# A change to a kernel

A Trainium2 kernel in raw Bass. Each change is traced through the code before it is run; then its result is given, and at the end why.

## The inputs

From the reference program:

~~~python
kernel_name = 'mk_rec_standalone_d1_rec_r8_0dc4d7'
~~~

The reference program's inputs, by name, type and shape:

~~~text
r_x_idx: int32 [2048, 26]
L0_rec_embed_table: float32 [26, 12500, 16]
L0_rec_w1_table: float32 [26, 12500]
L0_rec_w1_bias: float32 [1]
L0_rec_mlp_w1: float32 [416, 400]
L0_rec_mlp_b1: float32 [400]
L0_rec_mlp_w2: float32 [400, 400]
L0_rec_mlp_b2: float32 [400]
L0_rec_mlp_w3: float32 [400, 1]
L0_rec_mlp_b3: float32 [1]
L0_rec_cin_w0: float32 [128, 26, 26]
L0_rec_cin_w1: float32 [128, 128, 26]
L0_rec_cin_w2: float32 [128, 128, 26]
L0_rec_lin_w: float32 [384, 1]
L0_rec_lin_b: float32 [1]
~~~

## The kernel

This version passes the check below. Parts that the changes do not touch are left out, as marked.

~~~python
from contextlib import ExitStack
import numpy as np
import concourse.bass as bass
# ... lines 4 to 9 stand in the diff
AX = mybir.AxisListType
P = 128
BANK = 512
QUAD = BANK // P
GROUPS = (9, 9, 8)
LOOKS = 4
FIRST_LOOK = 3
LEAD = 2
EARLY = 18
COLS = 98
WIDE = 26
SHARES = 4
def look_tables():
    rows = np.arange(P)[:, None] + P * np.arange(SHARES)[None, :]
    return rows.astype(np.float32), np.broadcast_to(np.arange(WIDE, dtype=np.float32), (P, WIDE))
# ... lines 25 to 69 left out
def deepfm_cin_kernel(nc, x_idx, rows, w1_bias, mlp_w1, mlp_b1, mlp_w2, mlp_b2, mlp_w3, mlp_b3,
                      cin_w0, cin_w1, cin_w2, lin_w, lin_b, out):
    N, F = x_idx.shape
    R = rows.shape[1]
    D = R - 1
    V = rows.shape[0] // F
    K = cin_w0.shape[0]
    H = mlp_w1.shape[1]
    T = N // P
    HALF = F // 2
    N1, N2, N3 = GROUPS
    F2, F3 = N1, N1 + N2
    NW = sum(n * (n + 1) // 2 for n in GROUPS)
    ROW1 = NW
    NROW = NW + 1
    ORD = [N1 * N1, N2 * N2, N3 * N3]
    X12, X13, X23 = N1 * N2, N1 * N3, N2 * N3
    NX_ = X12 + X13 + X23
    WO = [0, ORD[0], ORD[0] + ORD[1]]
    XO = sum(ORD)
    LINO = XO + NX_
    NCOL = LINO + F
    NC = 3
    LIN = 96
    CK = [P, P, LIN + F]
    NQ = 4
    NU = NQ * NC
    NX = 2
    NPROD = NX + NU
    RING = 3
    C8 = D // 2
    XR = 2 * F
    ONE = XR
    LO = 64
    XK = LO + XR
    HR = H - 3 * P
    REST = LO + HR + 1
    HALF_P = P // 2
    LAST = V - COLS * (P - 1)
    YCOL = BANK - T
    assert COLS * P >= V > COLS * (P - 1) and WIDE * SHARES >= COLS and WIDE * R <= YCOL and K * F <= 2 * COLS * R
    assert K == P and XR < LO and NROW < P and NX_ - P - 1 == LIN and D == 16 and N % P == 0 and F == sum(GROUPS) and X12 <= P
    with ExitStack() as ctx:
        def sb(name, shape, dt=F32):
            return ctx.enter_context(nc.sbuf_tensor(name, shape, dt))
        def psum(name):
            return ctx.enter_context(nc.psum_tensor(name, [P, BANK], F32))
        def sem(name):
            return ctx.enter_context(nc.semaphore(name))
# ... lines 119 to 131 left out
        EMB = 3
        emb = [sb(f"emb{t}", [P, F, R]) for t in range(EMB)]
        by_pos = sb("by_pos", [P, D, F])
        xt = [sb(f"xt{b}", [P, C8, P], F32R) for b in range(2)]
# ... lines 136 to 139 left out
        left = room_a[:, 0:2 * BANK].rearrange("p (q n) -> p q n", q=2)
        folded = room_a[:, 2 * BANK:2 * BANK + P]
        sums = sb("sums", [P, 3 * BANK])
        acc = [sums[:, q * BANK:(q + 1) * BANK] for q in range(2)]
        prod_sum = sums[:, 2 * BANK:3 * BANK]
# ... lines 145 to 160 left out
        LW = COLS * R
        w1_space = sb("w1_space", [P, 2 * LW])
        w1 = w1_space[:, 0:K * F].rearrange("p (k f) -> p k f", f=F)
        m1_space = sb("m1_space", [P, 2 * LW])
        m1_raw = m1_space[:, 0:C8 * H].rearrange("p (c h) -> p c h", h=H)
# ... lines 166 to 170 left out
        look_v = sb("look_v", [P, T, LOOKS])
        look_row = sb("look_row", [P, T, LOOKS])
        look_col = sb("look_col", [P, T, LOOKS])
# ... lines 174 to 182 stand in the diff
        m_lin2 = sb("m_lin2", [P, F + 1])
        b_a = room_a[:, F * F:].rearrange("p (f g) -> p f g", g=F + 1)
# ... lines 185 to 200 stand in the diff
        by_row = sb("by_row", [P, 6, P])
        zw_hi = sb("zw_hi", [P, NC, P], F32R)
        zw_lo = sb("zw_lo", [P, NC, P], F32R)
        zt_hi = sb("zt_hi", [P, 2, LO + XR + LO], F32R)
        zt_lo = sb("zt_lo", [P, 2, LO + XR + LO], F32R)
        m1_hi = sb("m1_hi", [P, C8, H], F32R)
        m1_lo = sb("m1_lo", [P, C8 // 2, H], F32R)
        x_two = sb("x_two", [P, C8 // 2, P], F32R)
        m2_raw = w2_space[:, 0:4 * H].rearrange("p (c h) -> p c h", h=H)
# ... lines 210 to 224 left out
        y = sb("y", [P, T])
        ones = sb("ones", [P, 1])
# ... lines 227 to 233 stand in the diff
        ps_mlp = psum("ps_mlp")
        ps_y = psum("ps_y")
        idx0_in, idx_in, ix_step, ix_ready = sem("idx0_in"), sem("idx_in"), sem("ix_step"), sem("ix_ready")
        base_ready, tables_in, pick_in = sem("base_ready"), sem("tables_in"), sem("pick_in")
# ... lines 238 to 244 stand in the diff
        t_copied = sem("t_copied")
        y_blocks, yl_block, s_blocks = sem("y_blocks"), sem("yl_block"), sem("s_blocks")
        y_copied, y_stored = sem("y_copied"), [sem(f"y_stored{n}") for n in range(7)]
# ... lines 248 to 252 left out
        zt_hi_ready, zt_lo_ready = sem("zt_hi_ready"), sem("zt_lo_ready")
        m1_hi_ready, m2_hi_ready = sem("m1_hi_ready"), sem("m2_hi_ready")
        m1_lo_ready, m2_lo_ready, bias_ready = sem("m1_lo_ready"), sem("m2_lo_ready"), sem("bias_ready")
        look_zeroed, look_in, look_step = sem("look_zeroed"), [sem(f"look_in{i}") for i in range(LOOKS)], sem("look_step")
# ... lines 257 to 260 left out
        look_masked, looked = sem("look_masked"), sem("looked")
        gathered = [sem(f"gathered{t}") for t in range(T)]
        gathered_late = sem("gathered_late")
        by_pos_ready = sem("by_pos_ready")
# ... lines 265 to 269 left out
        quad_done, q_bank_free = sem("quad_done"), sem("q_bank_free")
        third_done, prod_ready, y_done = sem("third_done"), sem("prod_ready"), sem("y_done")
        tri_prod, tri_added, prod_added, folds = sem("tri_prod"), sem("tri_added"), sem("prod_added"), sem("folds")
# ... lines 273 to 275 left out
        h2_done, mlp_done, row_sums = sem("h2_done"), sem("mlp_done"), sem("row_sums")
# ... lines 277 to 283 left out
        def looks(t):
# ... lines 285 to 298 stand in the diff
            name, g, c0, col, ab, n_b, n_c, n_d = BLOCKS[n]
            n_a, here = GROUPS[g], {"y12": y12, "y13": y13, "y23": y23}[name]
            run = n_c * n_d
            order = [[run, n_a], [n_a * run, n_b]] if ab else [[run, n_b * n_a]]
            eng.dma_start(bass.AP(y_dram[n].tensor, y_dram[n].offset, order + [[1, run]]),
                          here[:, c0:c0 + run]).then_inc(y_stored[n], 16)
        def move(eng, n):
            name, g, c0, col, ab, n_b, n_c, n_d = BLOCKS[n]
            n_a = GROUPS[g]
            eng.wait_ge(y_stored[n], 16)
# ... lines 309 to 311 left out
        def move_lin(eng, g, col, n, row, offset, st_a):
            n_a = GROUPS[g]
# ... lines 314 to 323 stand in the diff
            sp.dma_start(idx_raw[:, 0:1, :], by_tile[:, 0:1, :]).then_inc(idx0_in, 16)
            sp.dma_start(idx_raw[:, 1:T, :], by_tile[:, 1:T, :]).then_inc(idx_in, 16)
            for h in range(2):
                ls = slice(HALF_P * h, HALF_P * (h + 1))
                sp.dma_start(w2[0:HALF_P, ls], cin_w2[0:HALF_P, ls]).then_inc(w2_in[h], 16)
            sp.wait_ge(w2_in[0], 16 * 2)
# ... lines 330 to 343 stand in the diff
            sp.wait_ge(moved_zeroed, 1)
            move(sp, 0)
            move(sp, 1)
            sp.wait_ge(y_stored[6], 16)
# ... lines 348 to 357 left out
            sp.wait_ge(look_zeroed, 1)
            for i in range(LOOKS):
                if i == 2:
                    sp.wait_ge(m2_zeroed, 1)
                    sp.dma_start(m2_raw[:, 0:3, :], mlp_w2[0:3 * P, :].rearrange("(c k) h -> k c h", k=P)).then_inc(m2_in, 16)
                    for r in (0, 32, LO):
                        sp.dma_start(m2_raw[r:r + HR, 3, :], mlp_w2[3 * P:H, :]).then_inc(m2_in, 16)
# ... lines 365 to 370 stand in the diff
                        "(p c) r -> p (c r)", c=COLS)).then_inc(look_in[i], 16)
# ... lines 372 to 383 stand in the diff
            sp.wait_ge(out_stored, 16)
# ... lines 385 to 401 left out
        def across(mat, g, h, width, swapped=False):
# ... lines 403 to 408 left out
        def _(act):
# ... lines 410 to 412 left out
            for h in range(2):
                ls = slice(HALF_P * h, HALF_P * (h + 1))
                act.dma_start(w2[HALF_P:P, ls], cin_w2[HALF_P:P, ls]).then_inc(w2_in[h], 16)
            act.wait_ge(w2_in[0], 16 * 2)
            for h in range(2):
                ls = slice(HALF_P * h, HALF_P * (h + 1))
# ... lines 419 to 437 stand in the diff
                               within(w0, g, F), ACT.Copy).then_inc(ap_ready, 1)
            def sum_first(t):
                act.activation(first_all[:], emb[t % EMB][:, :, D], ACT.Copy,
                               accum_out=first[:, t:t + 1]).then_inc(row_sums, 1)
            def copy_last_early():
                act.wait_ge(gathered[T - 1], 16 * EARLY)
                act.wait_ge(looked, look_no(T - 1, LOOKS))
                for fs in (slice(0, EARLY), slice(F - LOOKS, F)):
                    act.activation(by_pos[:, :, fs], emb[(T - 1) % EMB][:, fs, 0:D].rearrange("p f d -> p d f"), ACT.Copy)
            def copy_last_late():
                fs = slice(EARLY, F - LOOKS)
# ... lines 449 to 462 stand in the diff
                act.activation(xt[t % 2][0:XR, 4 * h:4 * h + 4, :], ps, ACT.Copy).then_inc(hi_ready, 1)
            def x_pairs(t):
                act.activation(x_two[0:XR], xt[t % 2][0:XR, 0:C8:2, :].bitcast(F32), ACT.Copy)
                act.activation(x_two[LO:XK], xt[t % 2][0:XR, 1:C8:2, :].bitcast(F32), ACT.Copy).then_inc(x_two_ready, 1)
            def x_full(t, h):
                act.wait_ge(lo_ready, x_no(t, h) + 1)
                act.activation(x32[t % 2][LO * h:LO * h + XR],
                               ps_s[x_no(t, h) % RING][0:XR, :].rearrange("p (c n) -> p c n", c=4),
                               ACT.Copy).then_inc(x32_ready, 1)
            def square(t, u):
                q, c = divmod(u, NC)
                ps, k = ps_s[s_no(t, u) % RING], (P, P, LIN)[c]
                act.wait_ge(filled, s_no(t, u) + 1)
                act.activation(z_hi[0:k, c, :], ps[0:k, :], ACT.Square)
                if c == 2:
                    act.activation(z_hi[LIN:LIN + F, c, :], ps[LIN:LIN + F, :], ACT.Copy)
                if c == 0:
                    if NQ * t + q >= 2:
                        act.wait_ge(prod_ready, NQ * t + q - 1)
                    act.activation(left[0:k, q % 2, :], ps[0:k, :], ACT.Square)
                act.activation(ps[0:k, :], ps[0:k, :], ACT.Square).then_inc(hi_ready, 1)
# ... lines 484 to 491 left out
            def hidden1_high(t):
                act.wait_ge(h1t_done, t + 1)
                act.activation(h1t_rest[:], ps_mlp[0:REST, 3 * P:BANK], ACT.Copy)
                act.activation(h1t_hi[:], ps_mlp[:, 0:3 * P].rearrange("p (c n) -> p c n", c=3),
                               ACT.Copy).then_inc(h1t_hi_ready, 1)
            def look_high(i):
                act.wait_ge(look_in[i], 48)
                act.activation(look_hi[i][:], look_raw[i][:], ACT.Copy).then_inc(look_hi_ready, 1)
            def second_high():
                act.wait_ge(m2_in, 16 * 6)
                act.activation(m2_hi[:], m2_raw[:, 0:3, :], ACT.Copy).then_inc(m2_hi_ready, 1)
# ... lines 503 to 510 stand in the diff
                        copy_last_late()
# ... lines 512 to 517 left out
                    if u == 7:
# ... lines 519 to 528 stand in the diff
                sum_first(t)
            act.wait_ge(b_done, 1)
            for h in range(2):
                act.activation(b_a[:, HALF * h:HALF * (h + 1), :],
                               ps_q[h][:, 0:HALF * (F + 1)].rearrange("p (f g) -> p f g", g=F + 1),
                               ACT.Copy).then_inc(b_copied, 1)
# ... lines 535 to 542 left out
            act.activation(y13, ps_y[0:X13, 0:X13 + X23], ACT.Copy).then_inc(y_copied, 1)
            act.activation(y23, ps_y[0:X23, X13 + X23:X13 + 2 * X23], ACT.Copy).then_inc(y_copied, 1)
            act.wait_ge(yl_block, 1)
            act.activation(yl, ps_s[2][0:F, 0:2 * NX_], ACT.Copy).then_inc(y_copied, 1)
            act.wait_ge(y_copied, 4)
            act.dma_start(yl_dram, yl).then_inc(y_stored[6], 16)
# ... lines 549 to 555 stand in the diff
            act.wait_ge(y_stored[6], 16)
            move_lin(act, 1, 0, N1, F2, NX_, N1)
            move_lin(act, 1, F3, N3, F2, X12 + X13, N3)
            move(act, 4)
            move_lin(act, 2, 0, N1, F3, NX_ + X12, N1)
            move_lin(act, 2, F2, N2, F3, NX_ + X12 + X13, N2)
            x_high(0, 0)
# ... lines 563 to 570 stand in the diff
                act.activation(by_row[0:k, n, 0:w], by_row_ps(n)[0:k, 0:w], ACT.Copy).then_inc(by_row_copied, 1)
            for c, k in ((1, P), (2, LIN)):
                act.activation(zw_hi[0:k, c, 0:NROW], by_row_ps(c + 3)[0:k, 0:NROW], ACT.Copy,
                               scale=0.5).then_inc(zw_hi_ready, 1)
            act.wait_ge(t_step, 2)
            act.wait_ge(const_ready, CONSTS)
# ... lines 577 to 594 left out
        def _(dve):
# ... lines 596 to 629 left out
            dve.scalar_tensor_tensor(look_key[:], look_share[:], float(P), look_row[:], ALU.mult,
# ... lines 631 to 660 stand in the diff
                                  across(w0, g, h, F), across(w0, g, h, F, True), ALU.add).then_inc(ap_ready, 1)
# ... lines 662 to 674 left out
            def times_left(t, q):
                dve.wait_ge(quad_done, NQ * t + q + 1)
                ps = ps_q[q % 2][0:NROW, :]
                dve.tensor_tensor(ps if q else acc[0][0:NROW, :], ps, left[0:NROW, q % 2, :],
                                  ALU.mult).then_inc(prod_ready, 1)
                if q == 0:
                    dve.nop().then_inc(q_bank_free, 1)
            def sum_of(q):
                return acc[q % 2] if q < NQ - 1 else prod_sum
            def add_product(t, q):
                dve.wait_ge(prod_ready, NQ * t + q + 1)
                if q == 3:
                    dve.wait_ge(tri_added, t + 1)
                    dve.wait_ge(q_bank_free, NQ * t + q)
                    if t:
                        dve.wait_ge(folds, t)
                dve.tensor_tensor(sum_of(q)[0:NROW, :], ps_q[q % 2][0:NROW, :], acc[(q - 1) % 2][0:NROW, :],
                                  ALU.add).then_inc(q_bank_free, 1)
# ... lines 693 to 701 left out
            def fold(t):
                dve.wait_ge(q_bank_free, NQ * t + NQ)
                if t:
                    dve.wait_ge(y_done, t)
                dve.tensor_reduce(folded[0:NROW, :], prod_sum[0:NROW, :].rearrange("p (j n) -> p n j", j=QUAD), AX.X,
                                  ALU.add).then_inc(folds, 1)
# ... lines 708 to 713 left out
            def hidden2(t):
                dve.wait_ge(h2_done, t + 1)
                dve.scalar_tensor_tensor(h2w3, ps_mlp[:, 0:H], 0.0, w3_all[:], ALU.max, ALU.mult,
                                         accum_out=mlp_out[:, t:t + 1]).then_inc(mlp_done, 1)
            def tile(t):
                for u in range(NC, NU):
# ... lines 720 to 731 left out
                    if looks(t + LEAD):
                        if u in PICKED:
# ... lines 734 to 739 stand in the diff
                times_third(t - 1)
                add_third(t - 1)
                add_product(t - 1, NQ - 1)
# ... lines 743 to 746 left out
                for u in range(NC):
# ... lines 748 to 759 stand in the diff
                fold(t - 1)
                hidden2(t - 1)
                z_low(t, 2)
            def second_low():
                dve.wait_ge(m2_hi_ready, 2)
                dve.tensor_tensor(m2_lo[:], m2_raw[:, 0:3, :], m2_hi[:].bitcast(F32), ALU.subtract).then_inc(m2_lo_ready, 1)
# ... lines 766 to 771 left out
            def keys_to_one_hot(t, i):
                if i == 0:
                    dve.wait_ge(keys_in[t % 2], 16 * ((t - FIRST_LOOK) // 2 + 1))
                n = look_no(t, i)
                if n >= 2:
                    dve.wait_ge(rows_out, n - 1)
                dve.tensor_tensor(one_hot[n % 2][:], key_row[t % 2][:, i:i + 1, :].to_broadcast([P, SHARES, P]),
                                  share_row.unsqueeze(2).to_broadcast([P, SHARES, P]),
                                  ALU.is_equal).then_inc(one_hot_ready, 1)
            def pick_row(t, i):
                n = look_no(t, i)
                dve.wait_ge(rows_out, n + 1)
                if t >= EMB:
                    dve.wait_ge(by_pos_ready, 2 * (t - EMB + 1))
                    dve.wait_ge(row_sums, t - EMB + 1)
                by_place = ps_y[:, 0:WIDE * R].rearrange("p (c r) -> p c r", r=R)
                dve.scalar_tensor_tensor(by_place, place.unsqueeze(2).to_broadcast([P, WIDE, R]),
                                         look_place[:, t, i:i + 1], by_place, ALU.is_equal,
                                         ALU.mult).then_inc(look_masked, 1)
                dve.wait_ge(look_masked, n + 1)
                dve.tensor_reduce(emb[t % EMB][:, F - LOOKS + i, :], by_place.rearrange("p c r -> p r c"), AX.X,
                                  ALU.add).then_inc(looked, 1)
            dve.wait_ge(b_copied, 2)
            for g, h, c, n in ACROSS:
# ... lines 796 to 810 stand in the diff
                dve.tensor_tensor(total[0:ORD[g], g, :], ps[0:ORD[g], 0:NCOL], moved[0:ORD[g], g, :],
# ... lines 812 to 816 left out
            dve.wait_ge(const_ready, CONSTS)
# ... lines 818 to 834 stand in the diff
                                         ALU.subtract).then_inc(zw_lo_ready, 1)
            for e in range(2):
                c = LO + F * e + F3
                dve.wait_ge(zt_hi_ready, e + 1)
                dve.scalar_tensor_tensor(zt_lo[0:X12, e, c:c + N3], t_pad[:, LIN + F3:LIN + F], 0.5,
                                         zt_hi[0:X12, e, c:c + N3].bitcast(F32), ALU.mult,
                                         ALU.subtract).then_inc(zt_lo_ready, 1)
            dve.wait_ge(zw_hi_ready, 3)
            dve.tensor_tensor(zw_lo[LIN:LIN + F, 2, 0:NW], ps_q[0][LIN:LIN + F, 0:NW],
                              zw_hi[LIN:LIN + F, 2, 0:NW].bitcast(F32), ALU.subtract).then_inc(zw_lo_ready, 1)
            z_low(0, 0)
            z_low(0, 1)
            dve.wait_ge(zw_hi_ready, 4)
# ... lines 848 to 853 stand in the diff
                    start_tile(t + 1)
                elif t + 1 < T:
# ... lines 856 to 858 left out
            dve.wait_ge(mlp_done, T)
            dve.wait_ge(bias_ready, 1)
            dve.scalar_tensor_tensor(partial[:], mlp_out[:], bias[:, 0:1], first[:], ALU.add,
# ... lines 862 to 870 stand in the diff
        @block.tensor
        def _(pe):
# ... lines 873 to 889 stand in the diff
            pe.transpose(ps_s[0][0:T * LOOKS, 0:P], look_key[:].rearrange("p t i -> p (t i)"), ident).then_inc(keys_out, 1)
# ... lines 891 to 905 left out
            for c, n, m in ((X1, N1, N2), (X2, N1, N3), (X3, N2, N3)):
                o = NX_ + c - XO
                mm = pe.matmul(ps_s[2][0:F, o:o + n * m].rearrange("p (b a) -> p b a", a=n), bp[:, LINO:NCOL],
# ... lines 909 to 921 left out
            def x_half(t, h):
                ps = ring_bank(x_no(t, h))
                pe.wait_ge(by_pos_ready, 2 * t + h + 1)
                for c in range(4):
                    d = 2 * (4 * h + c)
                    mm = pe.transpose(ps[0:XR, c * P:(c + 1) * P],
                                      by_pos[:, d:d + 2, :].rearrange("p d f -> p (d f)"), ident)
                mm.then_inc(filled, 1)
            def picked(t, u):
                q, c = divmod(u, NC)
                h, e = divmod(q, 2)
                ps = ring_bank(s_no(t, u))
                if u in (1, 2):
                    pe.wait_ge(x32_ready, 2 * t + u)
                if c == 0:
                    pe.wait_ge(lo_ready, x_no(t, h) + 1)
                pe.matmul(ps[0:CK[c], :], pick[:, e, c * P:c * P + CK[c]], xt[t % 2][:, 4 * h:4 * h + 4, :],
                          start=True, stop=True).then_inc(filled, 1)
            def main(t, u):
# ... lines 941 to 952 left out
                mm = pe.matmul(ps, hi_w, hi_x, start=False, stop=(c == NC - 1))
                if c == 1:
# ... lines 955 to 959 left out
                    mt = pe.matmul(ps_t[0:XK, :], zt_hi[:, e, w], hi_x, start=False, stop=(q == NQ - 1))
                    if q == NQ - 1:
                        mt.then_inc(third_done, 1)
# ... lines 963 to 977 stand in the diff
                pe.wait_ge(lo_ready, x_no(t, 1) + 1)
                for c in range(C8):
                    pe.matmul(ps_mlp[:, 0:H], x[0:XK, c, :], m1_hi[0:XK, c, :], start=(c == 0), stop=False)
                pe.wait_ge(x_two_ready, t + 1)
                for c in range(C8 // 2):
                    mm = pe.matmul(ps_mlp[:, 0:H], x_two[0:XK, c, :], m1_lo[0:XK, c, :], start=False,
                                   stop=(c == C8 // 2 - 1))
                mm.then_inc(h1_done, 1)
            def hidden1_transposed(t):
                pe.wait_ge(h1_ready, t + 1)
                for c, k in ((0, P), (1, P), (2, P), (3, REST)):
                    mm = pe.transpose(ps_mlp[0:k, c * P:(c + 1) * P], h1[:, c * P:c * P + k], ident)
                mm.then_inc(h1t_done, 1)
            def hidden2(t):
                if t == 0:
                    pe.wait_ge(m2_hi_ready, 2)
                    pe.wait_ge(m2_lo_ready, 2)
                pe.wait_ge(h1t_lo_ready, t + 1)
                for c in range(3):
                    pe.matmul(ps_mlp[:, 0:H], h1t_lo[:, c, :], m2_hi[:, c, :], start=(c == 0), stop=False)
                    pe.matmul(ps_mlp[:, 0:H], h1t_hi[:, c, :], m2_lo[:, c, :], start=False, stop=False)
                    pe.matmul(ps_mlp[:, 0:H], h1t_hi[:, c, :], m2_hi[:, c, :], start=False, stop=False)
                mm = pe.matmul(ps_mlp[:, 0:H], h1t_rest[:], m2_rest[:], start=False, stop=True)
                mm.then_inc(h2_done, 1)
            def look_rows(t, i):
# ... lines 1003 to 1008 left out
                for j in range(SHARES):
# ... lines 1010 to 1012 left out
                    mm = pe.matmul(o, one_hot[n % 2][:, j, :], look_lo[i][:, ws], start=False, stop=(j == SHARES - 1))
# ... lines 1014 to 1020 left out
            for n, col, k in blocks:
                if n != 3:
                    o, j = by_row_ps(n)[0:k, ROW1:NROW], n if n < 3 else n - 1
                    pe.matmul(o, ap_[:, col:col + k], lin[:, 0:1], start=(n % 4 == 0), stop=False)
                    pe.matmul(o, ident[0:k, 0:k], fm[0:k, j:j + 1], start=False, stop=False)
# ... lines 1026 to 1031 stand in the diff
                    mm = pe.matmul(by_row_ps(n)[0:k, 0:NW], total[0:ORD[g], g, col:col + k], to_sq[0:ORD[g], g, 0:NW],
                                   start=False, stop=(g == 2 and n in (1, 4)))
            mm.then_inc(by_row_done, 1)
# ... lines 1035 to 1041 left out
            pe.matmul(zlin, t_pad[:], cross_sq[0:X12, 0, 0:NW], start=False, stop=True).then_inc(zlin_done, 1)
            za = ps_t[:, 0:NROW]
            for g in range(3):
                pe.matmul(za, to_sq[0:ORD[g], g, :], by_row[0:ORD[g], g, 0:NROW], start=(g == 0), stop=False)
# ... lines 1046 to 1063 stand in the diff
                        hidden2(t)
# ... lines 1065 to 1088 stand in the diff
    from concourse.bass_utils import run_bass_kernel_spmd
    nc = bacc.Bacc("TRN2", target_bir_lowering=False, num_devices=1)
    emb = np.ascontiguousarray(inputs["L0_rec_embed_table"])
# ... lines 1092 to 1098 left out
    w1 = arrays["mlp_w1"]
# ... lines 1100 to 1104 left out
~~~

## The check

Each version is built for the chip and then run in the instruction-level simulator with its race detector on. The run must end, and the outputs must be finite and agree with the reference within bounds. A version can fail by a data race, a semaphore race, a deadlock, NaN or inf, wrong values, a read of memory that it has not written, or a refusal by the build. The simulator fills memory that was never written with NaN and refuses most reads of bytes that still belong to an earlier tile. The race detector takes semaphore waits and drains, with what follows from them, as order. Queue order serves between TensorE's matmuls and transposes, except in the row-tile case below; on another engine it does not order a compute instruction's write after an earlier compute instruction's read, whatever the distance. It also counts as data races, when nothing orders them, two engines on one PSUM bank and 32-partition quadrant, reads included; two matmuls from different row tiles of one tiling mode into one bank and quadrant; and two Pool instructions in which different Q7 cores both read or both write the same 16 partitions, the cores being counted from each operand's start partition. A wait on an engine's compute instruction covers its earlier compute instructions. Most reads of SBUF or PSUM bytes last written under another tensor's name are refused, padding included.

## Change 1, to the kernel above

~~~diff
--- before.py
+++ after.py
@@ -4,6 +4,7 @@
 from concourse import mybir
 F32 = mybir.dt.float32
 F32R = mybir.dt.float32r
+F16 = mybir.dt.float16
 I32 = mybir.dt.int32
 ALU = mybir.AluOpType
 ACT = mybir.ActivationFunctionType
@@ -174,9 +175,8 @@
         look_share = sb("look_share", [P, T, LOOKS])
         look_key = sb("look_key", [P, T, LOOKS])
         look_place = sb("look_place", [P, T, LOOKS])
-        room_b = sb("room_b", [P, 8 * P])
-        key_row = [room_b[:, b * LOOKS * P:(b + 1) * LOOKS * P].rearrange("p (i n) -> p i n", i=LOOKS) for b in range(2)]
-        key_t = sb("key_t", [T * LOOKS, P])
+        key_row = [sb(f"key_row{b}", [P, LOOKS, P], F16) for b in range(2)]
+        key_t = sb("key_t", [T * LOOKS, P], F16)
         one_hot = [sb(f"one_hot{b}", [P, SHARES, P], F32R) for b in range(2)]
         w2 = sb("w2", [P, K, F])
         lin = sb("lin", [P, 3])
@@ -185,16 +185,14 @@
         assert LINO + NCOL <= 3 * BANK
         ap_ = sums[:, 0:LINO]
         bp = sums[:, LINO:LINO + NCOL]
-        y12 = room_b[0:X12, 0:NX_]
-        y13 = room_b[0:X13, NX_:NX_ + X13 + X23]
-        y23 = room_b[0:X23, NX_ + X13 + X23:NX_ + X13 + 2 * X23]
-        yl = room_b[0:F, 8 * P - 2 * NX_:8 * P]
+        y12 = m1_space[0:X12, 0:NX_]
+        y13 = m1_space[0:X13, NX_:NX_ + X13 + X23]
+        y23 = m1_space[0:X23, NX_ + X13 + X23:NX_ + X13 + 2 * X23]
+        yl = m1_space[0:F, LW:LW + 2 * NX_]
         t_moved = sb("t_moved", [X12, 2, N3])
         t_own = sb("t_own", [X12, N3])
         t_part = sb("t_part", [X12, N3])
         t_pad = sb("t_pad", [X12, LIN + F])
-        w2_turn = m1_space[:, 0:K * F].rearrange("p (f k) -> p f k", k=K)
-        w1_turn = w2[:].rearrange("p k f -> p (k f)").rearrange("p (f k) -> p f k", k=K)
         w2_space = w2[:].rearrange("p k f -> p (k f)")
         moved = w2_space[:, 0:3 * NCOL].rearrange("p (g c) -> p g c", g=3)
         total = w2_space[:, 3 * NCOL:6 * NCOL].rearrange("p (g c) -> p g c", g=3)
@@ -227,7 +225,7 @@
         y_dram = [nc.dram_tensor(f"y{n}_scratch", (BLOCKS[n][5] * GROUPS[BLOCKS[n][1]] * BLOCKS[n][6] * BLOCKS[n][7],),
                                  F32).ap() for n in range(len(BLOCKS))]
         yl_dram = nc.dram_tensor("yl_scratch", (F, 2 * NX_), F32).ap()
-        key_dram = nc.dram_tensor("key_scratch", (T * LOOKS, P), F32).ap()
+        key_dram = nc.dram_tensor("key_scratch", (T * LOOKS, P), F16).ap()
         ps_s = [psum(f"ps_s{c}") for c in range(RING)]
         ps_t = psum("ps_t")
         ps_q = [psum("ps_q0"), psum("ps_q1")]
@@ -238,7 +236,6 @@
         m2_zeroed, m1_lo_zeroed = sem("m2_zeroed"), sem("m1_lo_zeroed")
         m1_zeroed, const_ready, moved_zeroed = sem("m1_zeroed"), sem("const_ready"), sem("moved_zeroed")
         w2_in, w1_in, w0_in = [sem(f"w2_in{h}") for h in range(2)], [sem(f"w1_in{h}") for h in range(2)], sem("w0_in")
-        w2_turned, w1_turned = [sem(f"w2_turned{h}") for h in range(2)], [sem(f"w1_turned{h}") for h in range(2)]
         lin_in, m1_in, m2_in, small_in = sem("lin_in"), sem("m1_in"), sem("m2_in"), sem("small_in")
         m_done, m_copied, b_done, b_copied = sem("m_done"), sem("m_copied"), sem("b_done"), sem("b_copied")
         ap_ready, bp_ready = sem("ap_ready"), sem("bp_ready")
@@ -285,14 +282,16 @@
             return LOOKS if FIRST_LOOK <= t < T else 0
         def look_no(t, i):
             return LOOKS * (t - FIRST_LOOK) + i
-        def looked_during(t):
-            return LOOKS * max(0, min(t + LEAD, T - 1) - FIRST_LOOK + 1)
+        def looked_by(t):
+            if looks(t + LEAD):
+                return look_no(t + LEAD, 1)
+            return 0 if t + LEAD < FIRST_LOOK else look_no(T - 1, LOOKS)
         LOOK_SPLIT = {3: 0, 5: 1, 7: 2, 9: 3}
-        KEYS = {3: 0, 5: 1, 8: 2, 10: 3}
-        ROWS = {3: 0, 6: 1, 8: 2, 11: 3}
-        PICKED = {6: 0, 9: 1, 11: 2}
+        ROWS = {0: 0, 3: 1, 6: 2, 9: 3}
+        KEYS = {4: 1, 7: 2, 10: 3}
+        PICKED = {3: 0, 6: 1, 9: 2}
         CONSTS = 15
-        WARM = 28
+        WARM, WARM_FIRST, WARM_LAST = 8, 6, (20, 8, 8)
         MOVES = [3 + 2, 2 + 2, 1 + 2]
         block = ctx.enter_context(nc.Block())
         def leave(eng, n):
@@ -314,10 +313,6 @@
             eng.dma_start(moved[0:n_a * n_a, g, LINO + col:LINO + col + n],
                           bass.AP(yl_dram.tensor, yl_dram.offset + row * 2 * NX_ + offset,
                                   [[st_a, n_a], [2 * NX_, n_a], [1, n]])).then_inc(moved_in[g], 16)
-        def turning(mat, h, e):
-            return mat[:, HALF_P * h:HALF_P * (h + 1), HALF * e:HALF * (e + 1)].rearrange("p k f -> p f k")
-        def turned(mat, h, e):
-            return mat[:, HALF * e:HALF * (e + 1), HALF_P * h:HALF_P * (h + 1)]
         @block.sync
         def _(sp):
             by_tile = x_idx.rearrange("(p t) f -> p t f", t=T)
@@ -330,14 +325,13 @@
             for h in range(2):
                 ls = slice(HALF_P * h, HALF_P * (h + 1))
                 sp.dma_start(w1[0:HALF_P, ls], cin_w1[0:HALF_P, ls]).then_inc(w1_in[h], 16)
+                if h == 0:
+                    sp.wait_ge(m1_zeroed, 1)
+                    sp.dma_start(m1_raw[0:XR, :, :], mlp_w1.rearrange("(c k) h -> k c h", k=XR)).then_inc(m1_in, 16)
+                    sp.dma_start(m1_raw[ONE:ONE + 1, C8 - 2, :], mlp_b1.rearrange("(o h) -> o h", o=1)).then_inc(m1_in, 16)
             sp.dma_start(w0, cin_w0).then_inc(w0_in, 16)
             sp.dma_start(tables[:], tables_dram).then_inc(tables_in, 16)
             sp.dma_start(pick[:].rearrange("p e c -> p (e c)").bitcast(F32), pick_dram).then_inc(pick_in, 16)
-            sp.wait_ge(m1_zeroed, 1)
-            by_pair = mlp_w1.rearrange("(c k) h -> k c h", k=XR)
-            sp.dma_start(m1_raw[0:XR, :, :], by_pair).then_inc(m1_in, 16)
-            sp.dma_start(m1_raw[LO:XK, :, :], by_pair).then_inc(m1_in, 16)
-            sp.dma_start(m1_raw[ONE:ONE + 1, C8 - 2, :], mlp_b1.rearrange("(o h) -> o h", o=1)).then_inc(m1_in, 16)
             for n, copies in enumerate((1, 1, 1, 2, 2, 3)):
                 sp.wait_ge(y_copied, copies)
                 leave(sp, n)
@@ -365,6 +359,8 @@
                     for r in (32, LO):
                         sp.dma_start(m2_raw[r + HR:r + HR + 1, 3, :], mlp_b2.rearrange("(o h) -> o h", o=1)).then_inc(m2_in, 16)
                     sp.wait_ge(look_zeroed, 2)
+                    for n in range(3, 6):
+                        sp.wait_ge(y_stored[n], 16)
                 at = (F - LOOKS + i) * V
                 for r, r_end in ((0, 112), (112, P - 1)):
                     sp.dma_start(look_raw[i][r:r_end, :], rows[at + r * COLS:at + r_end * COLS, :].rearrange(
@@ -372,12 +368,10 @@
                 sp.dma_start(look_raw[i][P - 1:P, 0:LAST * R], rows[at + (P - 1) * COLS:at + V, :].rearrange(
                     "(p c) r -> p (c r)", c=LAST)).then_inc(look_in[i], 16)
             sp.wait_ge(keys_stored, 16)
-            for n in range(3, 6):
-                sp.wait_ge(y_stored[n], 16)
             for t in range(FIRST_LOOK, T):
                 if t >= FIRST_LOOK + 2:
                     sp.wait_ge(one_hot_ready, look_no(t - 2, LOOKS))
-                sp.dma_start(key_row[t % 2], key_dram[LOOKS * t:LOOKS * (t + 1), :].partition_broadcast(P)
+                sp.dma_start(key_row[t % 2][:], key_dram[LOOKS * t:LOOKS * (t + 1), :].partition_broadcast(P)
                              ).then_inc(keys_in[t % 2], 16)
             sp.wait_ge(y_ready, 1)
             sp.dma_start(out.rearrange("(p t) o -> p (t o)", t=T), y[:]).then_inc(out_stored, 16)
@@ -419,19 +413,14 @@
                 act.dma_start(w1[HALF_P:P, ls], cin_w1[HALF_P:P, ls]).then_inc(w1_in[h], 16)
             act.wait_ge(lin_in, 16 * 3)
             act.activation(m_lin2[:, F:F + 1], lin[:, 1:2], ACT.Copy).then_inc(m_copied, 1)
-            for h in range(2):
-                act.wait_ge(w2_in[h], 16 * 2)
-                act.activation(turned(w2_turn, h, 0), turning(w2[:], h, 0), ACT.Copy).then_inc(w2_turned[h], 1)
             act.wait_ge(m_done, 1)
             act.activation(m_lin2[:, 0:F], ps_y[:, 0:F], ACT.Copy).then_inc(m_copied, 1)
-            for h in range(2):
-                act.wait_ge(w2_turned[h], 2)
-            for h in range(2):
-                act.wait_ge(w1_in[h], 16 * 2)
-                act.activation(turned(w1_turn, h, 0), turning(w1, h, 0), ACT.Copy).then_inc(w1_turned[h], 1)
             act.dma_start(w3_all[:], mlp_w3.rearrange("h o -> (o h)").partition_broadcast(P)).then_inc(small_in, 16)
             for c, v in enumerate((w1_bias, mlp_b3, lin_b)):
                 act.dma_start(bias3[:, c:c + 1], v.partition_broadcast(P)).then_inc(small_in, 16)
+            act.wait_ge(m1_in, 16 * 2)
+            act.activation(m1_hi[0:LO], m1_raw[0:LO], ACT.Copy).then_inc(m1_hi_ready, 1)
+            act.activation(m1_hi[LO:XK], m1_raw[0:XR], ACT.Copy).then_inc(m1_hi_ready, 1)
             act.wait_ge(w0_in, 16)
             for g in range(3):
                 act.activation(ap_[:, WO[g]:WO[g] + ORD[g]].rearrange("p (i j) -> p i j", j=GROUPS[g]),
@@ -449,14 +438,14 @@
                 act.wait_ge(gathered_late, 16 * (F - LOOKS - EARLY))
                 act.activation(by_pos[:, :, fs], emb[(T - 1) % EMB][:, fs, 0:D].rearrange("p f d -> p d f"),
                                ACT.Copy).then_inc(by_pos_ready, 2)
-            def copy_by_position(t):
-                act.wait_ge(gathered[t], 16 * (F - looks(t)))
-                if looks(t):
-                    act.wait_ge(looked, look_no(t, LOOKS))
-                for h in range(2):
-                    act.activation(by_pos[:, 8 * h:8 * h + 8, :],
-                                   emb[t % EMB][:, :, 8 * h:8 * h + 8].rearrange("p f d -> p d f"),
-                                   ACT.Copy).then_inc(by_pos_ready, 1)
+            def copy_by_position(t, h):
+                if h == 0:
+                    act.wait_ge(gathered[t], 16 * (F - looks(t)))
+                    if looks(t):
+                        act.wait_ge(looked, look_no(t, LOOKS))
+                act.activation(by_pos[:, 8 * h:8 * h + 8, :],
+                               emb[t % EMB][:, :, 8 * h:8 * h + 8].rearrange("p f d -> p d f"),
+                               ACT.Copy).then_inc(by_pos_ready, 1)
             def x_high(t, h):
                 act.wait_ge(filled, x_no(t, h) + 1)
                 ps = ps_s[x_no(t, h) % RING][0:XR, :].rearrange("p (c n) -> p c n", c=4)
@@ -503,8 +492,8 @@
                 act.activation(m2_rest[:], m2_raw[0:REST, 3, :], ACT.Copy).then_inc(m2_hi_ready, 1)
             def tile(t):
                 for u in range(NC, NU):
-                    if u == NU - 1 and t + 1 < T - 1:
-                        copy_by_position(t + 1)
+                    if u >= NU - 2 and t + 1 < T - 1:
+                        copy_by_position(t + 1, u - (NU - 2))
                     square(t, u)
                     if u == NU - 1 and t + 1 == T - 1:
                         copy_last_early()
@@ -519,10 +508,16 @@
                         hidden1_high(t)
             def start_tile(t):
                 x_high(t, 0)
-                x_high(t, 1)
-                square(t, 0)
-                x_full(t, 0)
-                x_full(t, 1)
+                if t < T - 1:
+                    x_full(t, 0)
+                    x_high(t, 1)
+                    x_full(t, 1)
+                    square(t, 0)
+                else:
+                    x_high(t, 1)
+                    x_full(t, 0)
+                    square(t, 0)
+                    x_full(t, 1)
                 square(t, 1)
                 square(t, 2)
                 x_pairs(t)
@@ -549,7 +544,8 @@
             act.activation(t_own[:], ps_y[0:X12, BANK - N3:BANK], ACT.Copy).then_inc(t_copied, 1)
             act.wait_ge(keys_out, 1)
             act.activation(key_t[:], ps_s[0][0:T * LOOKS, 0:P], ACT.Copy).then_inc(keys_copied, 1)
-            copy_by_position(0)
+            copy_by_position(0, 0)
+            copy_by_position(0, 1)
             act.wait_ge(moved_zeroed, 1)
             move(act, 3)
             move(act, 5)
@@ -563,8 +559,6 @@
             x_high(0, 1)
             x_full(0, 0)
             x_full(0, 1)
-            act.wait_ge(m1_in, 16 * 3)
-            act.activation(m1_hi[0:XK], m1_raw[0:XK], ACT.Copy).then_inc(m1_hi_ready, 1)
             act.wait_ge(by_row_done, 1)
             for n, k in enumerate(ORD + [F, P, NX_ - P]):
                 w = NW if n == 3 else NROW
@@ -631,30 +625,33 @@
                                      ALU.add).then_inc(look_step, 1)
             dve.scalar_tensor_tensor(look_place[:], look_share[:], -float(WIDE), look_col[:], ALU.mult,
                                      ALU.add).then_inc(look_step, 1)
-            def turn(here, raw, in_sem, out_sem, h):
-                dve.wait_ge(in_sem[h], 16 * 2)
-                dve.tensor_scalar(turned(here, h, 1), turning(raw, h, 1), 1.0, None, ALU.mult).then_inc(out_sem[h], 1)
+            dve.memset(m1_raw[32:LO], 0.0).then_inc(m1_zeroed, 1)
             dve.memset(ones[:], 1.0).then_inc(const_ready, 1)
             dve.memset(x_two[32:LO].bitcast(F32), 1.0).then_inc(const_ready, 1)
-            turn(w2_turn, w2[:], w2_in, w2_turned, 0)
-            dve.memset(xt[0][32:LO].bitcast(F32), 1.0).then_inc(const_ready, 1)
-            dve.memset(xt[0][96:P].bitcast(F32), 0.0).then_inc(const_ready, 1)
-            turn(w2_turn, w2[:], w2_in, w2_turned, 1)
             for b in range(2):
+                dve.memset(xt[b][32:LO].bitcast(F32), 1.0).then_inc(const_ready, 1)
+                dve.memset(xt[b][96:P].bitcast(F32), 0.0).then_inc(const_ready, 1)
                 dve.memset(x32[b][32:LO], 0.0).then_inc(const_ready, 1)
             dve.memset(h1[:, 3 * P + HR:], 0.0).then_inc(h1_zeroed, 1)
             dve.wait_ge(h1_zeroed, 1)
             for r in (32, LO):
                 c = 3 * P + r + HR
                 dve.memset(h1[:, c:c + 1], 1.0).then_inc(const_ready, 1)
-            for h in range(2):
-                dve.wait_ge(w2_turned[h], 2)
-            turn(w1_turn, w1, w1_in, w1_turned, 0)
             dve.memset(t_pad[:], 0.0).then_inc(const_ready, 1)
-            dve.memset(xt[1][32:LO].bitcast(F32), 1.0).then_inc(const_ready, 1)
-            turn(w1_turn, w1, w1_in, w1_turned, 1)
+            dve.memset(zw_hi[:].bitcast(F32), 0.0).then_inc(const_ready, 1)
+            dve.memset(zt_hi[:].bitcast(F32), 0.0).then_inc(const_ready, 1)
+            dve.memset(zw_lo[:].bitcast(F32), 0.0).then_inc(const_ready, 1)
+            dve.memset(zt_lo[:].bitcast(F32), 0.0).then_inc(const_ready, 1)
+            dve.memset(m1_lo[32:LO].bitcast(F32), 0.0).then_inc(m1_lo_zeroed, 1)
             dve.wait_ge(m_done, 1)
-            dve.memset(m1_raw[32:LO], 0.0).then_inc(m1_zeroed, 1)
+            dve.memset(moved, 0.0).then_inc(moved_zeroed, 1)
+            dve.wait_ge(m1_hi_ready, 1)
+            dve.wait_ge(m1_lo_zeroed, 1)
+            dve.tensor_tensor(m1_lo[0:ONE + 1], m1_raw[0:ONE + 1, 0:C8:2, :], m1_hi[0:ONE + 1, 0:C8:2, :].bitcast(F32),
+                              ALU.subtract).then_inc(m1_lo_ready, 1)
+            dve.wait_ge(m1_hi_ready, 2)
+            dve.tensor_tensor(m1_lo[LO:XK], m1_raw[0:XR, 1:C8:2, :], m1_hi[0:XR, 1:C8:2, :].bitcast(F32),
+                              ALU.subtract).then_inc(m1_lo_ready, 1)
             dve.wait_ge(w0_in, 16)
             for g, h, c, n in ACROSS:
                 dve.tensor_tensor(ap_[:, XO + c:XO + c + n].rearrange("p (i j) -> p i j", j=GROUPS[h]),
@@ -734,6 +731,8 @@
                             pick_row(t + LEAD, PICKED[u])
                         if u in KEYS:
                             keys_to_one_hot(t + LEAD, KEYS[u])
+                    if u == NU - 1 and looks(t + 1 + LEAD):
+                        keys_to_one_hot(t + 1 + LEAD, 0)
             def start_last():
                 t = T - 1
                 times_left(t - 1, NQ - 1)
@@ -748,12 +747,12 @@
                     z_low(t, u)
             def start_tile(t):
                 x_low(t, 0)
+                if looks(t - 1 + LEAD):
+                    pick_row(t - 1 + LEAD, LOOKS - 1)
                 x_low(t, 1)
                 times_left(t - 1, NQ - 1)
                 times_third(t - 1)
                 add_third(t - 1)
-                if looks(t - 1 + LEAD):
-                    pick_row(t - 1 + LEAD, LOOKS - 1)
                 z_low(t, 0)
                 add_product(t - 1, NQ - 1)
                 z_low(t, 1)
@@ -796,15 +795,9 @@
                 dve.tensor_tensor(bp[:, XO + c:XO + c + n].rearrange("p (i j) -> p i j", j=GROUPS[h]),
                                   across(b_a, g, h, F + 1), across(b_a, g, h, F + 1, True),
                                   ALU.add).then_inc(bp_ready, 1)
-            dve.memset(moved, 0.0).then_inc(moved_zeroed, 1)
-            dve.memset(zw_hi[:].bitcast(F32), 0.0).then_inc(const_ready, 1)
-            dve.memset(zt_hi[:].bitcast(F32), 0.0).then_inc(const_ready, 1)
-            dve.memset(zw_lo[:].bitcast(F32), 0.0).then_inc(const_ready, 1)
-            dve.memset(zt_lo[:].bitcast(F32), 0.0).then_inc(const_ready, 1)
-            dve.memset(xt[1][96:P].bitcast(F32), 0.0).then_inc(const_ready, 1)
-            dve.memset(w1_space[96:P, :].rearrange("p (i w) -> p i w", w=LW)[:, :, LAST * R:LW],
-                       0.0).then_inc(look_zeroed, 1)
-            dve.memset(m1_lo[32:LO].bitcast(F32), 0.0).then_inc(m1_lo_zeroed, 1)
+            for space in (w1_space, m1_space):
+                dve.memset(space[96:P, :].rearrange("p (i w) -> p i w", w=LW)[:, :, LAST * R:LW],
+                           0.0).then_inc(look_zeroed, 1)
             dve.wait_ge(s_blocks, 1)
             for g, ps in enumerate((ps_q[0], ps_q[1], ps_t)):
                 dve.wait_ge(moved_in[g], 16 * MOVES[g])
@@ -818,17 +811,7 @@
             dve.tensor_tensor(t_pad[:, LIN + F3:LIN + F], t_part[:], t_moved[:, 1, :], ALU.add).then_inc(t_step, 1)
             x_low(0, 0)
             x_low(0, 1)
-            dve.wait_ge(m1_hi_ready, 1)
-            dve.wait_ge(m1_lo_zeroed, 1)
-            dve.tensor_tensor(m1_lo[0:ONE + 1], m1_raw[0:ONE + 1, 0:C8:2, :], m1_hi[0:ONE + 1, 0:C8:2, :].bitcast(F32),
-                              ALU.subtract)
-            dve.tensor_tensor(m1_lo[LO:XK], m1_raw[LO:XK, 1:C8:2, :], m1_hi[LO:XK, 1:C8:2, :].bitcast(F32),
-                              ALU.subtract).then_inc(m1_lo_ready, 1)
-            dve.wait_ge(m1_lo_ready, 1)
-            dve.memset(m1_space[96:P, :].rearrange("p (i w) -> p i w", w=LW)[:, :, LAST * R:LW],
-                       0.0).then_inc(look_zeroed, 1)
             dve.wait_ge(zw_hi_ready, 2)
-            dve.memset(m2_raw[0:96, 3, :], 0.0).then_inc(m2_zeroed, 1)
             for c, k in ((1, P), (2, LIN)):
                 dve.scalar_tensor_tensor(zw_lo[0:k, c, 0:NROW], by_row_ps(c + 3)[0:k, 0:NROW], 0.5,
                                          zw_hi[0:k, c, 0:NROW].bitcast(F32), ALU.mult,
@@ -848,6 +831,7 @@
             dve.tensor_tensor(zw_lo[:, 0, 0:NROW], ps_t[:, 0:NROW], zw_hi[:, 0, 0:NROW].bitcast(F32),
                               ALU.subtract).then_inc(zw_lo_ready, 1)
             z_low(0, 2)
+            dve.memset(m2_raw[0:96, 3, :], 0.0).then_inc(m2_zeroed, 1)
             for t in range(T):
                 tile(t)
                 if t + 1 < T - 1:
@@ -862,9 +846,10 @@
                                      ALU.add).then_inc(partial_ready, 1)
             times_third(T - 1)
             add_third(T - 1)
-            times_left(T - 1, NQ - 1)
-            add_product(T - 1, NQ - 1)
-            fold(T - 1)
+            dve.wait_ge(quad_done, NQ * T)
+            dve.wait_ge(folds, T - 1)
+            dve.tensor_tensor(prod_sum[0:NROW, :], ps_q[(NQ - 1) % 2][0:NROW, :], left[0:NROW, (NQ - 1) % 2, :],
+                              ALU.mult).then_inc(prod_ready, 1)
             dve.wait_ge(partial_ready, 1)
             dve.wait_ge(y_done, T)
             dve.tensor_tensor(y[:], ps_y[:, YCOL:YCOL + T], partial[:], ALU.add).then_inc(y_ready, 1)
@@ -873,17 +858,17 @@
             pe.wait_ge(lin_in, 16 * 3)
             for h in range(2):
                 ls = slice(HALF_P * h, HALF_P * (h + 1))
-                pe.wait_ge(w2_turned[h], 2)
+                pe.wait_ge(w2_in[h], 16 * 2)
                 for g in range(F):
-                    mm = pe.matmul(ps_y[ls, g:g + 1], w2_turn[:, g, ls], lin[:, 2:3], start=True, stop=True)
+                    mm = pe.matmul(ps_y[ls, g:g + 1], w2[:, ls, g], lin[:, 2:3], start=True, stop=True)
             mm.then_inc(m_done, 1)
             pe.wait_ge(m_copied, 2)
             for h in range(2):
                 ls = slice(HALF_P * h, HALF_P * (h + 1))
-                pe.wait_ge(w1_turned[h], 2)
+                pe.wait_ge(w1_in[h], 16 * 2)
                 for f in range(F):
                     c = (f % HALF) * (F + 1)
-                    mm = pe.matmul(ps_q[f // HALF][ls, c:c + F + 1], w1_turn[:, f, ls], m_lin2[:], start=True, stop=True)
+                    mm = pe.matmul(ps_q[f // HALF][ls, c:c + F + 1], w1[:, ls, f], m_lin2[:], start=True, stop=True)
             mm.then_inc(b_done, 1)
             pe.wait_ge(tables_in, 16)
             pe.wait_ge(look_step, 10)
@@ -963,15 +948,28 @@
                 if c == NC - 1:
                     mm.then_inc(quad_done, 1)
             def sum_products(t):
-                if looked_during(t):
-                    pe.wait_ge(looked, looked_during(t))
+                if looked_by(t + 1):
+                    pe.wait_ge(looked, looked_by(t + 1))
                 pe.wait_ge(folds, t + 1)
                 pe.matmul(ps_y[:, YCOL + t:YCOL + t + 1], folded[0:NROW, :], ones[0:NROW, :],
                           start=True, stop=True).then_inc(y_done, 1)
+            def sum_last():
+                t = T - 1
+                pe.wait_ge(looked, look_no(T - 1, LOOKS))
+                pe.wait_ge(tri_added, T)
+                parts = [(mat, j) for mat in (acc[(NQ - 2) % 2], prod_sum) for j in range(QUAD)]
+                for n, (mat, j) in enumerate(parts):
+                    if n == QUAD:
+                        pe.wait_ge(prod_ready, NQ * T)
+                    mm = pe.matmul(ps_y[:, YCOL + t:YCOL + t + 1], mat[0:NROW, j * P:(j + 1) * P], ones[0:NROW, :],
+                                   start=(n == 0), stop=(n == 2 * QUAD - 1))
+                mm.then_inc(y_done, 1)
+            def keep_warm(ps, times):
+                for n in range(times):
+                    pe.matmul(ps[:, 0:H], m1_hi[0:XK, 0, 0:P], m1_hi[0:XK, 1, :], start=True, stop=True)
             def hidden1(t):
                 if t == 0:
-                    pe.wait_ge(m1_hi_ready, 1)
-                    pe.wait_ge(m1_lo_ready, 1)
+                    pe.wait_ge(m1_lo_ready, 2)
                 if t:
                     pe.wait_ge(mlp_done, t)
                 x = xt[t % 2]
@@ -1026,6 +1024,8 @@
             for n in range(WARM):
                 pe.matmul(ps_s[2][:, 0:2 * (XK + LO)], zw_hi[:, 0, :], zt_hi[:].rearrange("p e c -> p (e c)"),
                           start=True, stop=True)
+            pe.wait_ge(m1_hi_ready, 2)
+            keep_warm(ps_s[2], WARM)
             for g in range(3):
                 pe.wait_ge(total_ready, g + 1)
                 for n, col, k in (blocks[0], blocks[3], blocks[2], blocks[1], blocks[5], blocks[4]):
@@ -1046,18 +1046,21 @@
             pe.matmul(za, cross_sq[:, 0, :], by_row[:, 4, 0:NROW], start=False, stop=False)
             pe.matmul(za, cross_sq[0:NX_ - P, 1, :], by_row[0:NX_ - P, 5, 0:NROW], start=False,
                       stop=True).then_inc(za_done, 1)
+            keep_warm(ps_mlp, WARM_FIRST)
             pe.wait_ge(zw_lo_ready, 4)
             pe.wait_ge(zt_lo_ready, 2)
             for t in range(T):
                 after = t + 1 if t + 1 < T else None
                 for u in range(NU):
+                    if after is not None and after < T - 1 and u in (9, 10):
+                        x_half(after, u - 9)
                     main(t, u)
                     if u + NC < NU:
                         picked(t, u + NC)
-                    if u == 1 and 0 < t < T - 1:
-                        sum_products(t - 1)
                     if u == 2:
                         hidden1(t)
+                    if u == 3 and t:
+                        sum_products(t - 1)
                     if u == 4:
                         hidden1_transposed(t)
                     if u == 8 and after is None:
@@ -1065,24 +1068,24 @@
                     if looks(t + LEAD):
                         if u in ROWS:
                             look_rows(t + LEAD, ROWS[u])
-                    if after is not None and after < T - 1:
-                        if u == 9:
-                            x_half(after, 0)
-                        if u == 10:
-                            x_half(after, 1)
                 if after is None:
-                    sum_products(t)
-                else:
-                    if after == T - 1:
-                        hidden2(t)
-                        sum_products(t)
-                        x_half(after, 0)
-                        x_half(after, 1)
+                    sum_last()
+                elif after < T - 1:
                     picked(after, 0)
-                    if after < T - 1:
-                        hidden2(t)
+                    hidden2(t)
                     picked(after, 1)
                     picked(after, 2)
+                else:
+                    hidden2(t)
+                    pe.wait_ge(mlp_done, T - 1)
+                    keep_warm(ps_mlp, WARM_LAST[0])
+                    x_half(after, 0)
+                    x_half(after, 1)
+                    keep_warm(ps_mlp, WARM_LAST[1])
+                    picked(after, 0)
+                    picked(after, 1)
+                    picked(after, 2)
+                    keep_warm(ps_mlp, WARM_LAST[2])
 def kernel(**inputs):
     import numpy as np
     import concourse.bacc as bacc
~~~

### Trace

1. Hunks, in order.
- F16 is added. `key_row`, `key_t` and `key_dram` become F16, and `room_b` goes.
- `y12`, `y13`, `y23`, `yl` move into `m1_space`. `w2_turn`, `w1_turn` and their semaphores go.
- `looked_by`, ROWS, KEYS, PICKED and WARM change.
- SP: `m1_raw` loads earlier with two DMAs, and the `y_stored[3..5]` waits move before `look_raw[2]`.
- ACT: the turns go, `m1_hi` is written early in two parts, `copy_by_position` takes h, and `start_tile` is reordered.
- DVE: memsets and `m1_lo` move early, `m2_zeroed` moves late, picks and keys move, and the last fold is replaced.
- PE: strided stationaries, `sum_last`, `keep_warm`, an earlier `x_half`, and `sum_products` at u 3.

2. F16 keys. `look_key` is share*128+row, at most 511, which fp16 holds exactly. `key_t`, `key_dram` and `key_row` share one dtype, so no DMA casts. The compare takes F16 and F32 inputs, and VectorE computes in fp32. SBUF shrinks: 4096 bytes of `room_b` become 2048, and `key_t` halves.

3. Removed turns. `w2[:, ls, g]` is [128, 64] with step F along the free dimension, a legal element step. PE waits `w2_in[h]` at 32, which is 16 from SP and 16 from ACT. `w1_in` is alike. Both reads are of plain DMA destinations under their own names.

4. Is `moved` zeroed too early over `w2`? DVE waits `m_done`, incremented after the last w2 matmul. `w1_turn`, which used those bytes, is gone. Closed.

5. `m1_raw`. DVE zeroes [32:64], SP waits `m1_zeroed`, then loads 0:52 and row 52, so `m1_in` = 32. ACT reads [0:64], all written, and then writes `m1_hi[64:116]` from [0:52], a start-64 output of 52 partitions. `m1_lo` uses inputs that both start at partition 0. It waits `m1_hi_ready` 1 then 2 and `m1_lo_zeroed`. `m1_lo_ready` reaches 2, which `hidden1` waits.

6. Could SP wait `m1_zeroed` while DVE waits for the tables that SP loads later? The memset follows the `look_key` and `look_place` arithmetic, which the printed operands derive from indices. The printed users of `share_row` and `place` are much later. The lines before are left out; no printed line makes a cycle.

7. `const_ready`: ones 1, x_two 1, the b loop 6, h1 2, t_pad 1, zw and zt 4. That is 15 = CONSTS.

8. y blocks in `m1_space`. ACT overwrites `m1_raw` bytes that DVE reads for `m1_lo`. DVE's `bp_ready` increments come later in its stream, and the y matmuls use those bp columns. The exact PE wait is left out, but it must cover them. The `look_zeroed` memset takes partitions 96 up, while y uses at most 81. SP waits `look_zeroed` 2 and `y_stored[3..5]` before loading look 2. Blocks 0, 1 and 6 are awaited in printed SP lines; the remaining block's move is in left-out lines.

9. `m2_zeroed` now follows `z_low(0, 2)`. The bytes overlap `moved` and `total`, whose readers finished before `zw_hi_ready` 4, which DVE waited. SP's look 2 and m2 loads wait for it; the printed consumers are helpers called from the tile phase. No cycle is seen.

10. Look pipeline, t=1 (tile 3). `keys_to_one_hot(3, 0)` runs at DVE t=0, u=11, and PE `look_rows(3,0)` at u=0. DVE picks 0 at u=3, and makes key 1 at u=4. PE at u=3 needs that key; z 4 was filled by `picked` at u=1, so DVE reaches it. PE at u=6 needs the key made at DVE u=7, filled from u=4. PE at u=9 needs key 3 at DVE u=10, filled from u=7. ACT's copy before `square(t,10)` needs `looked` for tile t+1, finished in DVE `start_tile(t)`. No cycle. One-hot reuse waits `rows_out` n-1, which was reached three slots before.

11. `sum_products(t-1)` at u=3 waits `looked_by(t)` = `look_no(t+2, 1)`, exactly pick 0, so DVE is off `ps_y`. `look_rows` 1 comes after it on PE. For t=T-2 and T-1 it waits all picks, the last being made in `start_tile(T-2)`. The fold it waits for is in the start of tile t. Closed.

12. `x_half(after, 0)` before `main(t, 9)`: its bank held s(t,9), whose square and low part need no main(t,9). For h=1, s(t,10) needs ACT to pass copy half 0 only. Copy half 1 precedes `square(t, 11)`, filled at u=8. Closed.

13. ACT `start_tile`: `x_full(t,0)` now precedes `x_high(t,1)`. It waits DVE `x_low(t,0)`, which needs only `x_high(t,0)`. DVE's pick between the two x_lows needs `look_rows` 3 of PE's previous u=9. `hi_ready` keeps the order x0, x1, s0. `x32` reuse is covered: `times_third(t-2)` precedes `x_low(t,0)` on DVE. In the last tile, `square(t,0)` needs `picked(after,0)`, which needs only `lo_ready`.

14. Last sum. The old product was `ps_q[1]*left + acc[0]`, then folded. Now `prod_sum` takes the product and `sum_last` adds four quarters each of `acc[0]` and `prod_sum`. DVE waits `folds` T-1 before overwriting `prod_sum`. `prod_ready` reaches NQ*T, `tri_added` T covers `acc[0]`, and `y_done` totals T. The eight matmuls form one group with one start and no interleaving. The Trainium skill says `first_mm` clears bits, not data, so the other y columns survive.

15. `keep_warm` at the end of tile T-2 waits `mlp_done` T-1, so DVE's read of `ps_mlp` is over. Does DVE reach `hidden2(T-2)` before it needs `x_half(T-1)`? Its place in `start_last` is left out. The old PE order forced fold before the x parts, and `hidden2` naturally sits with it.

16. `keep_warm(ps_mlp, WARM_FIRST)` runs before `zw_lo_ready` 4. If `by_row_ps(4)` or (5) were in `ps_mlp`, DVE's zw_lo reads would collide, since the skill makes a same-bank, same-quadrant access a collision. The mapping is left out. `n % 4 == 0` starts a bank, so blocks 4 and 5 share the second bank; blocks 0..3 share the first, which ACT alone is seen to read, through the `by_row` copies. With `ps_mlp` first or unused this is safe. The `ps_s[2]` warm-up reuses a bank that WARM already writes.

17. No printed line gives a certain fault. The riskiest access is the `ps_mlp` warm-up after `za_done`. It rests on the unseen bank mapping, whereas the later warm-up is closed by `pe.wait_ge(mlp_done, T - 1)`. A pass is forecast, with a bank race or a `start_last` deadlock as the remainder.

Verdict before the run: it passes the check (chance of passing: 77 in 100).

### Result

The version passed the check. It also gave the right result on a Trainium2 chip.

## Why change 1 passed

A near version failed with a data race:

~~~text
RaceCondition: Single-core race (core 0)
READ(zt_hi) without proper synchronization with prior op WRITE(zt_hi) which is Activation instruction #53, but this READ is only synchronized with Activation instructions through #50.
Prior Instruction I-1346 : ACT Activation wait:S[const_ready]>=15 out=[dt.float32r@zt_hi_set+82:[[360, 81], [1, 8]]] in=[dt.float32@t_pad_set+114:[[122, 81], [1, 8]], 0, 0.5, 0] func=ActivationFunctionType.Copy  update:S[zt_hi_ready]++1
[cut]
~~~

From that version to this one:

~~~diff
--- before.py
+++ after.py
@@ -967,9 +967,7 @@
             def keep_warm(ps, times):
                 for n in range(times):
-                    pe.matmul(ps[:, 0:2 * (XK + LO)], zw_hi[:, 0, :], zt_hi[:].rearrange("p e c -> p (e c)"),
-                              start=True, stop=True)
+                    pe.matmul(ps[:, 0:H], m1_hi[0:XK, 0, 0:P], m1_hi[0:XK, 1, :], start=True, stop=True)
             def hidden1(t):
                 if t == 0:
-                    pe.wait_ge(m1_hi_ready, 2)
                     pe.wait_ge(m1_lo_ready, 2)
                 if t:
@@ -1027,4 +1025,5 @@
                 pe.matmul(ps_s[2][:, 0:2 * (XK + LO)], zw_hi[:, 0, :], zt_hi[:].rearrange("p e c -> p (e c)"),
                           start=True, stop=True)
+            pe.wait_ge(m1_hi_ready, 2)
             keep_warm(ps_s[2], WARM)
             for g in range(3):
~~~

The easiest place to break is the added `keep_warm(ps_mlp, WARM_FIRST)`. It stands after `za_done` but before `pe.wait_ge(zw_lo_ready, 4)` and `pe.wait_ge(zt_lo_ready, 2)`. In the near version `keep_warm` read `zw_hi` and `zt_hi`. No wait ordered that read after ACT's write of `zt_hi` from `t_pad` (`update:S[zt_hi_ready]++1`), and the message says the read was ordered only through Activation #50, while the write is #53. The message does not name the call. It is likely the `WARM_FIRST` one: both `ps_s[2]` warm-ups precede `by_row_done`, which ACT awaits before its copies, and the `WARM_LAST` calls follow the `zt_lo_ready` wait.

Here `keep_warm` reads `m1_hi[0:XK, 0, 0:P]` and `m1_hi[0:XK, 1, :]`. ACT fills partitions 0 to 63 and 64 to 115 early, each with an increment. `pe.wait_ge(m1_hi_ready, 2)` stands before the first `keep_warm`, so it covers every later one, and no printed line writes `m1_hi` again. The older `WARM` loop still reads `zt_hi`; `by_row_done` protects it. The deciding rule is the check's: waits and what follows from them count as order between engines.

The trace in hindsight. The forecast was right, but the real risk was only half traced. Step 5 established both writes of `m1_hi`; step 16, on the deciding call, asked about the `ps_mlp` bank and not about the operands read, and never cited `pe.wait_ge(m1_hi_ready, 2)`. Step 10 is false at "which was reached three slots before": key 2 at u=7 waits for the rows of u=0, key 3 at u=10 for u=3, the next key 0 at u=11 for u=6, so the gaps are 7, 7 and 5. Steps 6, 8, 15 and 16 rested partly on left-out lines; the passing run settles their start-up cycle, y-block order, `start_last` deadlock and bank doubts for the simulator.

To carry over. When filler matmuls are added to keep TensorE busy, check who still writes their operands at each call site, and that waits put each of those writes either before the calls there or, as `by_row_done` does for the older `WARM` loop, after them.
